# DLRM tower: new PE step order for the MLP layers between Gram parts, and later, chunked loading of the first-layer pair weights

A Trainium2 kernel in raw Bass, reviewed for correctness before it was run.

## The reference

~~~python
import numpy as np
import jax
import jax.numpy as jnp
def _softmax(x, axis=-1):
    return jax.nn.softmax(x, axis=axis)
def _gelu(x):
    return jax.nn.gelu(x, approximate=True)
def _silu(x):
    return jax.nn.silu(x)
def _sigmoid(x):
    return jax.nn.sigmoid(x)
def _layernorm(x, axis=-1, eps=1e-05):
    m = jnp.mean(x, axis=axis, keepdims=True)
    v = jnp.var(x, axis=axis, keepdims=True)
    return (x - m) / jnp.sqrt(v + eps)
def _scatter_add(tgt, idx, src, axis=0):
    return tgt.at[idx].add(src)
def _segment_sum(src, seg, n):
    return jax.ops.segment_sum(src, seg, n)
kernel_name = 'mk_dlrm_tower_d1_rec_r8_a03df4'
def setup_inputs(seed: int=0):
    np.random.seed(seed)
    _w = jnp.asarray
    def _rec_inputs():
        import jax
        import jax.numpy as jnp
        _tk = jax.random.key(seed)
        ids = jnp.stack([jax.random.randint(jax.random.fold_in(_tk, 200 + f), (512,), 0, v, jnp.int32) for f, v in enumerate([125000, 1000, 12500, 12500, 1250, 12500, 1250, 1000, 1000, 1000, 1000, 1000, 12500, 1000, 1000, 1000, 1250, 12500, 1000, 1250, 1250, 1250, 12500, 12500, 12500, 1000])], axis=1)
        tbl_0 = 0.05 * jax.random.normal(jax.random.fold_in(_tk, 500 + 0), (125000, 128), jnp.float32)
        tbl_1 = 0.05 * jax.random.normal(jax.random.fold_in(_tk, 500 + 1), (1000, 128), jnp.float32)
        tbl_2 = 0.05 * jax.random.normal(jax.random.fold_in(_tk, 500 + 2), (12500, 128), jnp.float32)
        tbl_3 = 0.05 * jax.random.normal(jax.random.fold_in(_tk, 500 + 3), (12500, 128), jnp.float32)
        tbl_4 = 0.05 * jax.random.normal(jax.random.fold_in(_tk, 500 + 4), (1250, 128), jnp.float32)
        tbl_5 = 0.05 * jax.random.normal(jax.random.fold_in(_tk, 500 + 5), (12500, 128), jnp.float32)
        tbl_6 = 0.05 * jax.random.normal(jax.random.fold_in(_tk, 500 + 6), (1250, 128), jnp.float32)
        tbl_7 = 0.05 * jax.random.normal(jax.random.fold_in(_tk, 500 + 7), (1000, 128), jnp.float32)
        tbl_8 = 0.05 * jax.random.normal(jax.random.fold_in(_tk, 500 + 8), (1000, 128), jnp.float32)
        tbl_9 = 0.05 * jax.random.normal(jax.random.fold_in(_tk, 500 + 9), (1000, 128), jnp.float32)
        tbl_10 = 0.05 * jax.random.normal(jax.random.fold_in(_tk, 500 + 10), (1000, 128), jnp.float32)
        tbl_11 = 0.05 * jax.random.normal(jax.random.fold_in(_tk, 500 + 11), (1000, 128), jnp.float32)
        tbl_12 = 0.05 * jax.random.normal(jax.random.fold_in(_tk, 500 + 12), (12500, 128), jnp.float32)
        tbl_13 = 0.05 * jax.random.normal(jax.random.fold_in(_tk, 500 + 13), (1000, 128), jnp.float32)
        tbl_14 = 0.05 * jax.random.normal(jax.random.fold_in(_tk, 500 + 14), (1000, 128), jnp.float32)
        tbl_15 = 0.05 * jax.random.normal(jax.random.fold_in(_tk, 500 + 15), (1000, 128), jnp.float32)
        tbl_16 = 0.05 * jax.random.normal(jax.random.fold_in(_tk, 500 + 16), (1250, 128), jnp.float32)
        tbl_17 = 0.05 * jax.random.normal(jax.random.fold_in(_tk, 500 + 17), (12500, 128), jnp.float32)
        tbl_18 = 0.05 * jax.random.normal(jax.random.fold_in(_tk, 500 + 18), (1000, 128), jnp.float32)
        tbl_19 = 0.05 * jax.random.normal(jax.random.fold_in(_tk, 500 + 19), (1250, 128), jnp.float32)
        tbl_20 = 0.05 * jax.random.normal(jax.random.fold_in(_tk, 500 + 20), (1250, 128), jnp.float32)
        tbl_21 = 0.05 * jax.random.normal(jax.random.fold_in(_tk, 500 + 21), (1250, 128), jnp.float32)
        tbl_22 = 0.05 * jax.random.normal(jax.random.fold_in(_tk, 500 + 22), (12500, 128), jnp.float32)
        tbl_23 = 0.05 * jax.random.normal(jax.random.fold_in(_tk, 500 + 23), (12500, 128), jnp.float32)
        tbl_24 = 0.05 * jax.random.normal(jax.random.fold_in(_tk, 500 + 24), (12500, 128), jnp.float32)
        tbl_25 = 0.05 * jax.random.normal(jax.random.fold_in(_tk, 500 + 25), (1000, 128), jnp.float32)
        _rk = jax.random.fold_in(_tk, 7)
        r_dense_features = -0.000520686 + 1.00062 * jax.random.normal(jax.random.fold_in(_rk, 101), (512, 128), jnp.float32)
        W_top1 = 0.0405887 * jax.random.normal(jax.random.fold_in(_tk, 801), (607, 512), jnp.float32)
        W_top2 = 0.0441942 * jax.random.normal(jax.random.fold_in(_tk, 802), (512, 256), jnp.float32)
        W_top3 = 0.0625 * jax.random.normal(jax.random.fold_in(_tk, 803), (256, 1), jnp.float32)
        b_top1 = jnp.zeros((512,), jnp.float32)
        b_top2 = jnp.zeros((256,), jnp.float32)
        return (r_dense_features, ids, tbl_0, tbl_1, tbl_2, tbl_3, tbl_4, tbl_5, tbl_6, tbl_7, tbl_8, tbl_9, tbl_10, tbl_11, tbl_12, tbl_13, tbl_14, tbl_15, tbl_16, tbl_17, tbl_18, tbl_19, tbl_20, tbl_21, tbl_22, tbl_23, tbl_24, tbl_25, W_top1, b_top1, W_top2, b_top2, W_top3)
    r_dense_features, ids, tbl_0, tbl_1, tbl_2, tbl_3, tbl_4, tbl_5, tbl_6, tbl_7, tbl_8, tbl_9, tbl_10, tbl_11, tbl_12, tbl_13, tbl_14, tbl_15, tbl_16, tbl_17, tbl_18, tbl_19, tbl_20, tbl_21, tbl_22, tbl_23, tbl_24, tbl_25, W_top1, b_top1, W_top2, b_top2, W_top3 = _rec_inputs()
    def _L0_rec_setup():
        import jax, jax.numpy as jnp
        import numpy as np
        F = 26
        N = F + 1
        _TRIU_I, _TRIU_J = np.triu_indices(N, k=1)
        key = jax.random.key(seed)
        k1, k2 = jax.random.split(key)
        B, D = (2048, 128)
        dense_features = jax.random.normal(k1, (B, D), dtype=jnp.float32)
        sparse_features = jax.random.normal(k2, (B, F, D), dtype=jnp.float32)
        return {'dense_features': dense_features, 'sparse_features': sparse_features}
    _L0_rec_all = _L0_rec_setup()
    _L0_rec_in = {k: v for k, v in _L0_rec_all.items() if k in ()}
    del _L0_rec_all
    return {'r_dense_features': r_dense_features, 'ids': ids, 'tbl_0': tbl_0, 'tbl_1': tbl_1, 'tbl_2': tbl_2, 'tbl_3': tbl_3, 'tbl_4': tbl_4, 'tbl_5': tbl_5, 'tbl_6': tbl_6, 'tbl_7': tbl_7, 'tbl_8': tbl_8, 'tbl_9': tbl_9, 'tbl_10': tbl_10, 'tbl_11': tbl_11, 'tbl_12': tbl_12, 'tbl_13': tbl_13, 'tbl_14': tbl_14, 'tbl_15': tbl_15, 'tbl_16': tbl_16, 'tbl_17': tbl_17, 'tbl_18': tbl_18, 'tbl_19': tbl_19, 'tbl_20': tbl_20, 'tbl_21': tbl_21, 'tbl_22': tbl_22, 'tbl_23': tbl_23, 'tbl_24': tbl_24, 'tbl_25': tbl_25, 'W_top1': W_top1, 'b_top1': b_top1, 'W_top2': W_top2, 'b_top2': b_top2, 'W_top3': W_top3}
def reference(r_dense_features, ids, tbl_0, tbl_1, tbl_2, tbl_3, tbl_4, tbl_5, tbl_6, tbl_7, tbl_8, tbl_9, tbl_10, tbl_11, tbl_12, tbl_13, tbl_14, tbl_15, tbl_16, tbl_17, tbl_18, tbl_19, tbl_20, tbl_21, tbl_22, tbl_23, tbl_24, tbl_25, W_top1, b_top1, W_top2, b_top2, W_top3):
    import jax
    import jax.numpy as jnp
    def _L0_rec_ref(dense_features, sparse_features):
        import jax, jax.numpy as jnp
        import numpy as np
        F = 26
        N = F + 1
        _TRIU_I, _TRIU_J = np.triu_indices(N, k=1)
        combined = jnp.concatenate([dense_features[:, None, :], sparse_features], axis=1)
        interactions = jnp.einsum('bnd,bmd->bnm', combined, combined)
        interactions_flat = interactions[:, _TRIU_I, _TRIU_J]
        return jnp.concatenate([dense_features, interactions_flat], axis=1)
    e = jnp.stack([tbl_0[ids[:, 0]], tbl_1[ids[:, 1]], tbl_2[ids[:, 2]], tbl_3[ids[:, 3]], tbl_4[ids[:, 4]], tbl_5[ids[:, 5]], tbl_6[ids[:, 6]], tbl_7[ids[:, 7]], tbl_8[ids[:, 8]], tbl_9[ids[:, 9]], tbl_10[ids[:, 10]], tbl_11[ids[:, 11]], tbl_12[ids[:, 12]], tbl_13[ids[:, 13]], tbl_14[ids[:, 14]], tbl_15[ids[:, 15]], tbl_16[ids[:, 16]], tbl_17[ids[:, 17]], tbl_18[ids[:, 18]], tbl_19[ids[:, 19]], tbl_20[ids[:, 20]], tbl_21[ids[:, 21]], tbl_22[ids[:, 22]], tbl_23[ids[:, 23]], tbl_24[ids[:, 24]], tbl_25[ids[:, 25]]], axis=1)
    z = _L0_rec_ref(r_dense_features, e)
    z = z.reshape(z.shape[0], -1)
    h = jnp.concatenate([z, r_dense_features], axis=1)
    h = jnp.maximum(h @ W_top1 + b_top1, 0.0)
    h = jnp.maximum(h @ W_top2 + b_top2, 0.0)
    y = h @ W_top3
    return y
_drawn_inputs = setup_inputs
def setup_inputs(seed=0):
    import zlib
    import numpy as np
    out = dict(_drawn_inputs(seed))
    spreads = {'b_top1': (0.0, 0.1), 'b_top2': (0.0, 0.1)}
    factors = {}
    for name, (base, spread) in spreads.items():
        noise = np.random.default_rng([zlib.crc32(name.encode()), seed]).standard_normal(out[name].shape)
        drawn = base * np.exp(spread * noise) if base else spread * noise
        out[name] = jnp.asarray(drawn.astype(out[name].dtype))
    for name, factor in factors.items():
        out[name] = (out[name] * factor).astype(out[name].dtype)
    return out
~~~

## The kernel before

This version passed the check below.

~~~python
from contextlib import ExitStack
import concourse.bass as bass
from concourse import mybir
ALU = mybir.AluOpType
ACT = mybir.ActivationFunctionType
F32 = mybir.dt.float32
F32R = mybir.dt.float32r
I32 = mybir.dt.int32
P = 128
QUAD = 32
TABLES = 26
FEATURES = TABLES + 1
H1, H2 = 512, 256
M1, M2 = H1 // P, H2 // P
ONEHOT = [1, 7, 8, 9, 10, 11, 13, 14]
GATHERED = [f for f in range(TABLES) if f not in ONEHOT]
SLOTS = [0] + [f + 1 for f in GATHERED] + [f + 1 for f in ONEHOT] + [0]
DENSE_AGAIN = FEATURES
FIRST_ONEHOT = 1 + len(GATHERED)
PER_GROUP = 4
GROUPS = -(-len(GATHERED) // PER_GROUP)
RING = 8
TBL_P = 125
TBL_RING = 3
VEC_RING = 8
ACT_EVERY = 5
ACT_RING = 4
LENGTH = {"dense": 9, "onehot": 35, "group": 4, "gram": 17, "l1": 11, "l2": 9, "l3": 4}
GATHER, START, LANDING = 10.4, 72, 50
WARM_UP = 14
COUPLES = TABLES // 2
CHUNKS = -(-COUPLES // 4)
BLOCK = 4
GRAM_ROWS = (BLOCK - 1) * QUAD + FEATURES + 1
PART = 8
PARTS = P // (PART * BLOCK)
def pair_row(a, b):
    i, j = min(a, b), max(a, b)
    return P + i * FEATURES - i * (i + 1) // 2 + j - i - 1
def takes_second(slot, u):
    if slot == 0 or slot == DENSE_AGAIN:
        return slot == DENSE_AGAIN
    v, second = divmod(slot - 1, 2)
    return bool(second) if v > u else not second
def pe_order(tiles):
    order, clock = [], START
    groups = [("group", t, g) for t in range(tiles) for g in range(GROUPS)]
    landing = {(t, g): LANDING + GATHER * (t * len(GATHERED) + min((g + 1) * PER_GROUP, len(GATHERED)))
               for _, t, g in groups}
    def run(step):
        nonlocal clock
        order.append(step)
        clock += LENGTH[step[0]]
        while groups and landing[groups[0][1:]] <= clock:
            order.append(groups.pop(0))
            clock += LENGTH["group"]
    for h in range(len(ONEHOT)):
        run(("onehot", h, 0))
        if h == 0:
            run(("dense", 0, 0))
    layers = []
    for t in range(tiles):
        while layers and landing[t, GROUPS - 1] > clock:
            run(layers.pop(0))
        while groups and groups[0][1] <= t:
            clock = max(clock, landing[groups[0][1:]])
            run(groups.pop(0))
        for k in range(PARTS):
            run(("gram", t, k))
            for _ in range(-(-len(layers) // (PARTS - k))):
                run(layers.pop(0))
        layers = [("l1", t, m) for m in range(M1)] + [("l2", t, m) for m in range(M2)] + [("l3", t, 0)]
    for step in layers:
        run(step)
    return order
def dlrm_tower_kernel(nc, dense, ids, ids_rows, tables, w_pairs, w_dense, w_top2, columns, second, out):
    B = dense.shape[0]
    TILES = B // P
    NH = len(ONEHOT)
    DEPTH = tables[ONEHOT[0]].shape[0] // TBL_P
    order = pe_order(TILES)
    units = [s for s in order if s[0] in ("dense", "group", "l3")]
    unit_of = {s: n for n, s in enumerate(units)}
    act_tiles = [n for n in range(NH * DEPTH) if n % ACT_EVERY == ACT_EVERY - 1]
    vec_tiles = [n for n in range(NH * DEPTH) if n % ACT_EVERY != ACT_EVERY - 1]
    def group_tables(g):
        return range(g * PER_GROUP, min((g + 1) * PER_GROUP, len(GATHERED)))
    ctx = ExitStack()
    with ctx:
        def sb(name, shape, dt=F32):
            return ctx.enter_context(nc.sbuf_tensor(name, shape, dt))
        def pb(name, shape, dt=F32):
            return ctx.enter_context(nc.psum_tensor(name, shape, dt))
        def sem(name):
            return ctx.enter_context(nc.semaphore(name))
        feat = sb("feat", [P, B, QUAD])
        dense_rows = sb("dense_rows", [P, TILES, P])
        dense_t = sb("dense_t", [P, B])
        rows = sb("rows", [P, RING, PER_GROUP, P])
        ids_sb = sb("ids_sb", [P, TILES, TABLES], I32)
        ident = sb("ident", [P, P])
        ids_all = sb("ids_all", [P, NH, B], I32)
        row_no_i = sb("row_no_i", [P, DEPTH], I32)
        row_no = sb("row_no", [P, DEPTH])
        minus_row_no = sb("minus_row_no", [P, DEPTH])
        tbl = sb("tbl", [P, TBL_RING, DEPTH, P])
        tbl_hi = sb("tbl_hi", [P, TBL_RING, DEPTH, P], F32R)
        tbl_lo = sb("tbl_lo", [P, TBL_RING, DEPTH, P], F32R)
        vec_onehot = sb("vec_onehot", [P, VEC_RING, B], F32R)
        act_onehot = sb("act_onehot", [P, ACT_RING, B], F32R)
        distance = sb("distance", [P, 2, B])
        w1 = sb("w1", [P, CHUNKS, H1])
        wd2 = sb("wd2", [P, 2, H1])
        wd = wd2[:, 0, :]
        y = wd2[0:1, 1, :]
        w2 = sb("w2", [P, M1, H2])
        columns_sb = sb("columns_sb", [P, M2 + M1 + M2])
        w3, b1, b2 = columns_sb[:, 0:M2], columns_sb[:, M2:M2 + M1], columns_sb[:, M2 + M1:]
        second_sb = sb("second_sb", [P, CHUNKS, PART], I32)
        pairs = sb("pairs", [P, 2, CHUNKS, P])
        h1 = sb("h1", [P, M1, P])
        h2 = sb("h2", [P, M2, P])
        unit_ps = [pb(f"unit_ps{i}", [P, B]) for i in range(2)]
        gram_ps = [pb(f"gram_ps{i}", [P, PART, P]) for i in range(2)]
        mlp_ps = [pb(f"mlp_ps{i}", [P, 4, P]) for i in range(2)]
        rows_landed = [sem(f"rows_landed{r}") for r in range(RING)]
        ids_landed = sem("ids_landed")
        ids_all_landed = [sem(f"ids_all_landed{h}") for h in range(NH)]
        dense_landed = sem("dense_landed")
        tbl_landed = [sem(f"tbl_landed{r}") for r in range(TBL_RING)]
        w1_landed = sem("w1_landed")
        wd_landed = sem("wd_landed")
        w2_landed = sem("w2_landed")
        columns_landed = sem("columns_landed")
        second_landed = sem("second_landed")
        ident_zeroed = sem("ident_zeroed")
        ident_ready = sem("ident_ready")
        iota_ready = sem("iota_ready")
        row_no_ready = sem("row_no_ready")
        pads_zeroed = sem("pads_zeroed")
        pairs_zeroed = sem("pairs_zeroed")
        wd_ready = sem("wd_ready")
        unit_ready = sem("unit_ready")
        unit_stored = sem("unit_stored")
        product_ready = sem("product_ready")
        product_stored = sem("product_stored")
        tbl_hi_ready = sem("tbl_hi_ready")
        tbl_lo_ready = sem("tbl_lo_ready")
        vec_onehot_ready = sem("vec_onehot_ready")
        vec_onehot_used = sem("vec_onehot_used")
        distance_ready = sem("distance_ready")
        act_onehot_ready = sem("act_onehot_ready")
        act_onehot_used = sem("act_onehot_used")
        gram_ready = sem("gram_ready")
        first_stored = sem("first_stored")
        second_stored = sem("second_stored")
        l1_ready = sem("l1_ready")
        h1_stored = sem("h1_stored")
        l2_ready = sem("l2_ready")
        h2_stored = sem("h2_stored")
        out_written = sem("out_written")
        block = ctx.enter_context(nc.Block())
        def halves(h):
            return [slice(0, DEPTH // 2), slice(DEPTH // 2, DEPTH)] if h == 0 else [slice(0, DEPTH)]
        def released(tiles, i, used):
            if tiles[i] % DEPTH == DEPTH - 1:
                return product_ready, tiles[i] // DEPTH + 1
            return used, sum(n % DEPTH != DEPTH - 1 for n in tiles[:i + 1])
        def product_bank(h):
            return gram_ps[h % 2][:, 0:B // P, :].rearrange("p a x -> p (a x)")
        def couple_parts(s, which, part, t):
            lo = s * QUAD + part * PART
            for q in range(4):
                n = len(range(q, COUPLES, 4))
                c0 = s * TABLES + 2 * q + which
                src = gram_ps[part % 2][QUAD * s:QUAD * s + FEATURES + 1, :, c0:c0 + 8 * (n - 1) + 1:8]
                dst = pairs[QUAD * q:QUAD * q + FEATURES + 1, t % 2, 0:n, lo:lo + PART]
                yield dst, src.rearrange("p x c -> p c x"), second_sb[QUAD * q:QUAD * q + FEATURES + 1, 0:n, :]
        @block.sync
        def _(sp):
            def load_table(h):
                if h >= TBL_RING:
                    sp.wait_ge(tbl_lo_ready, h - TBL_RING + 2)
                src = tables[ONEHOT[h]].rearrange("(p k) d -> p k d", k=DEPTH)
                even = TBL_P // 16 * 16
                sp.dma_start(tbl[0:even, h % TBL_RING, :, :], src[0:even]).then_inc(tbl_landed[h % TBL_RING], 16)
                sp.dma_start(tbl[even:TBL_P, h % TBL_RING, :, :], src[even:TBL_P]).then_inc(tbl_landed[h % TBL_RING], 16)
            def load_ids(h):
                sp.dma_start(ids_all[:, h, :], ids_rows[h:h + 1, :].broadcast_to((P, B)))\
                    .then_inc(ids_all_landed[h], 16)
            sp.dma_start(ids_sb[:, :, :], ids.rearrange("p (t f) -> p t f", t=TILES)).then_inc(ids_landed, 16)
            load_table(0)
            load_ids(0)
            load_table(1)
            load_ids(1)
            sp.dma_start(dense_rows[:, :, :], dense.rearrange("(t p) d -> p t d", p=P)).then_inc(dense_landed, 16)
            for h in range(2, NH):
                load_table(h)
                load_ids(h)
            sp.dma_start(second_sb[:, :, :], second.rearrange("p (c x) -> p c x", c=CHUNKS)).then_inc(second_landed, 16)
            sp.dma_start(wd2[:, :, :], w_dense.rearrange("(a p) n -> p a n", p=P)).then_inc(wd_landed, 16)
            sp.dma_start(w1[:, :, :], w_pairs.rearrange("p (c n) -> p c n", n=H1)).then_inc(w1_landed, 16)
            sp.dma_start(w2[:, :, :], w_top2.rearrange("(k p) n -> p k n", p=P)).then_inc(w2_landed, 16)
            sp.dma_start(columns_sb[:, :], columns).then_inc(columns_landed, 16)
            sp.wait_ge(unit_stored, len(units))
            sp.dma_start(out.rearrange("(a b) n -> a (b n)", a=1), y[:, :]).then_inc(out_written, 16)
            sp.wait_ge(out_written, 16)
        @block.gpsimd
        def _(pool):
            nc.gpsimd.memset(ident[:, :], 0.0).then_inc(ident_zeroed, 1)
            nc.gpsimd.iota(row_no_i[:, :], [[1, DEPTH]], base=0, channel_multiplier=DEPTH).then_inc(iota_ready, 1)
            pool.wait_ge(ident_zeroed, 1)
            nc.gpsimd.affine_select(out=ident[:, :], in_=ident[:, :], compare_op=ALU.not_equal, fill=1.0,
                                    base=0, pattern=[[-1, P]], channel_multiplier=1).then_inc(ident_ready, 1)
            pool.wait_ge(ids_landed, 16)
            for n in range(TILES * GROUPS):
                t, g = divmod(n, GROUPS)
                if n >= RING:
                    pool.wait_ge(unit_ready, unit_of[("group",) + divmod(n - RING, GROUPS)] + 1)
                for k, i in enumerate(group_tables(g)):
                    f = GATHERED[i]
                    nc.gpsimd.indirect_dma_start(
                        out=rows[:, n % RING, k, :], out_offset=None, in_=tables[f],
                        in_offset=bass.IndirectOffsetOnAxis(ap=ids_sb[:, t, f:f + 1], axis=0),
                    ).then_inc(rows_landed[n % RING], 16)
        @block.scalar
        def _(act):
            def table_hi(h):
                act.wait_ge(tbl_landed[h % TBL_RING], 32 * (h // TBL_RING + 1))
                if h >= TBL_RING:
                    act.wait_ge(product_ready, h - TBL_RING + 1)
                for ks in halves(h):
                    nc.scalar.activation(tbl_hi[0:TBL_P, h % TBL_RING, ks, :], tbl[0:TBL_P, h % TBL_RING, ks, :],
                                         ACT.Copy).then_inc(tbl_hi_ready, 1)
            def onehot_tiles(h):
                if h == 0:
                    act.wait_ge(row_no_ready, 2)
                act.wait_ge(ids_all_landed[h], 16)
                mine = [(i, n % DEPTH) for i, n in enumerate(act_tiles) if n // DEPTH == h]
                for i, k in mine:
                    if i >= 2:
                        act.wait_ge(act_onehot_ready, i - 1)
                    nc.scalar.activation(distance[0:TBL_P, i % 2, :], ids_all[0:TBL_P, h, :], ACT.Square,
                                         bias=minus_row_no[0:TBL_P, k:k + 1]).then_inc(distance_ready, 1)
                for i, k in mine:
                    if i >= ACT_RING:
                        act.wait_ge(*released(act_tiles, i - ACT_RING, act_onehot_used))
                    act.wait_ge(distance_ready, i + 1)
                    nc.scalar.activation(act_onehot[0:TBL_P, i % ACT_RING, :], distance[0:TBL_P, i % 2, :], ACT.Relu,
                                         bias=1.0, scale=-1.0).then_inc(act_onehot_ready, 1)
            table_hi(0)
            onehot_tiles(0)
            table_hi(1)
            for step in order:
                kind, a, b = step
                if kind == "onehot":
                    if a + 1 < NH:
                        onehot_tiles(a + 1)
                    if a + 2 < NH:
                        table_hi(a + 2)
                    act.wait_ge(product_ready, a + 1)
                    nc.scalar.activation(feat[:, :, FIRST_ONEHOT + a], product_bank(a), ACT.Copy)\
                        .then_inc(product_stored, 1)
                elif kind in ("dense", "group"):
                    ps = unit_ps[unit_of[step] % 2]
                    act.wait_ge(unit_ready, unit_of[step] + 1)
                    if kind == "dense":
                        nc.scalar.activation(dense_t[:, :].rearrange("p (t s x) -> p t s x", t=TILES, s=BLOCK),
                                             ps[:, :].rearrange("p (t x s) -> p t s x", t=TILES, s=BLOCK), ACT.Copy)
                        nc.scalar.activation(feat[:, :, 0], ps[:, :], ACT.Copy)
                        last = nc.scalar.activation(feat[:, :, DENSE_AGAIN], ps[:, :], ACT.Copy)
                    else:
                        n, s = len(group_tables(b)), 1 + group_tables(b)[0]
                        last = nc.scalar.activation(feat[:, a * P:(a + 1) * P, s:s + n],
                                                    ps[:, 0:n * P].rearrange("p (k x) -> p x k", x=P), ACT.Copy)
                    last.then_inc(unit_stored, 1)
                elif kind == "gram":
                    act.wait_ge(gram_ready, PARTS * a + b + 1)
                    if a == 0 and b == 0:
                        act.wait_ge(pairs_zeroed, 1)
                    if a >= 2 and b == 0:
                        act.wait_ge(l1_ready, M1 * (a - 1))
                    for s in range(4):
                        for dst, src, _ in couple_parts(s, 0, b, a):
                            last = nc.scalar.activation(dst, src, ACT.Copy)
                        last.then_inc(first_stored, 1)
                elif kind == "l1":
                    act.wait_ge(l1_ready, M1 * a + b + 1)
                    if a == 0 and b == 0:
                        act.wait_ge(columns_landed, 16)
                    if a and b == 0:
                        act.wait_ge(l2_ready, M2 * a)
                    nc.scalar.activation(h1[:, b, :], mlp_ps[b % 2][:, 0, :], ACT.Relu, bias=b1[:, b:b + 1])\
                        .then_inc(h1_stored, 1)
                elif kind == "l2":
                    act.wait_ge(l2_ready, M2 * a + b + 1)
                    if a and b == 0:
                        act.wait_ge(unit_ready, unit_of["l3", a - 1, 0] + 1)
                    nc.scalar.activation(h2[:, b, :], mlp_ps[b % 2][:, 1, :], ACT.Relu, bias=b2[:, b:b + 1])\
                        .then_inc(h2_stored, 1)
                elif kind == "l3":
                    act.wait_ge(unit_ready, unit_of[step] + 1)
                    if a == 0:
                        act.wait_ge(wd_ready, 1)
                    nc.scalar.activation(y[:, a * P:(a + 1) * P].rearrange("p (x s) -> p s x", s=BLOCK),
                                         unit_ps[unit_of[step] % 2][0:1, 0:P].rearrange("p (s x) -> p s x", s=BLOCK),
                                         ACT.Copy).then_inc(unit_stored, 1)
        @block.vector
        def _(dve):
            dve.wait_ge(iota_ready, 1)
            nc.vector.tensor_copy(row_no[:, :], row_no_i[:, :]).then_inc(row_no_ready, 1)
            nc.vector.tensor_scalar(minus_row_no[:, :], row_no_i[:, :], -1.0, None, ALU.mult).then_inc(row_no_ready, 1)
            nc.vector.memset(pairs[:, :, :, :], 0.0).then_inc(pairs_zeroed, 1)
            nc.vector.memset(feat[:, :, FEATURES + 1:QUAD], 0.0).then_inc(pads_zeroed, 1)
            dve.wait_ge(row_no_ready, 2)
            for h in range(NH):
                if h >= TBL_RING:
                    dve.wait_ge(product_ready, h - TBL_RING + 1)
                for c, ks in enumerate(halves(h)):
                    dve.wait_ge(tbl_hi_ready, h + 1 + min(h, 1) + c)
                    nc.vector.tensor_tensor(tbl_lo[0:TBL_P, h % TBL_RING, ks, :], tbl[0:TBL_P, h % TBL_RING, ks, :],
                                            tbl_hi[0:TBL_P, h % TBL_RING, ks, :].bitcast(F32), ALU.subtract)\
                        .then_inc(tbl_lo_ready, 1)
                    dve.wait_ge(ids_all_landed[h], 16)
                    for i, n in enumerate(vec_tiles):
                        k = n % DEPTH
                        if n // DEPTH != h or not ks.start <= k < ks.stop:
                            continue
                        if i >= VEC_RING:
                            dve.wait_ge(*released(vec_tiles, i - VEC_RING, vec_onehot_used))
                        nc.vector.tensor_scalar(vec_onehot[0:TBL_P, i % VEC_RING, :], ids_all[0:TBL_P, h, :],
                                                row_no[0:TBL_P, k:k + 1], None, ALU.is_equal)\
                            .then_inc(vec_onehot_ready, 1)
            dve.wait_ge(wd_landed, 16)
            nc.vector.tensor_tensor(wd[:, :], wd2[:, 0, :], wd2[:, 1, :], ALU.add).then_inc(wd_ready, 1)
            dve.wait_ge(second_landed, 16)
            for t in range(TILES):
                for part in range(PARTS):
                    for s in range(4):
                        dve.wait_ge(first_stored, 4 * (PARTS * t + part) + s + 1)
                        for dst, src, mask in couple_parts(s, 1, part, t):
                            last = nc.vector.copy_predicated(dst, mask, src)
                    last.then_inc(second_stored, 1)
        @block.tensor
        def _(pe):
            pe.wait_ge(ident_ready, 1)
            for _ in range(WARM_UP):
                nc.tensor.matmul(unit_ps[0][:, 0:P], ident[:, :], ident[:, :], start=True, stop=True)
            def bank(step):
                u = unit_of[step]
                if u >= 2:
                    pe.wait_ge(unit_stored, u - 1)
                return unit_ps[u % 2]
            def dense_unit():
                pe.wait_ge(dense_landed, 16)
                ps = bank(("dense", 0, 0))
                for t in range(TILES):
                    last = nc.tensor.transpose(ps[:, t * P:(t + 1) * P], dense_rows[:, t, :], ident[:, :])
                last.then_inc(unit_ready, 1)
            def group(t, g):
                n = t * GROUPS + g
                ps = bank(("group", t, g))
                pe.wait_ge(rows_landed[n % RING],
                           sum(16 * len(group_tables(m % GROUPS)) for m in range(n % RING, n + 1, RING)))
                for k in range(len(group_tables(g))):
                    last = nc.tensor.transpose(ps[:, k * P:(k + 1) * P], rows[:, n % RING, k, :], ident[:, :])
                last.then_inc(unit_ready, 1)
            def onehot_product(h):
                if h >= 2:
                    pe.wait_ge(product_stored, h - 1)
                for k in range(DEPTH):
                    if k in (ks.start for ks in halves(h)):
                        pe.wait_ge(tbl_lo_ready, h + 1 + min(h, 1) + k // (DEPTH // 2))
                    n = h * DEPTH + k
                    if n in act_tiles:
                        i = act_tiles.index(n)
                        pe.wait_ge(act_onehot_ready, i + 1)
                        tile, used = act_onehot[0:TBL_P, i % ACT_RING, :], act_onehot_used
                    else:
                        i = vec_tiles.index(n)
                        pe.wait_ge(vec_onehot_ready, i + 1)
                        tile, used = vec_onehot[0:TBL_P, i % VEC_RING, :], vec_onehot_used
                    nc.tensor.matmul(product_bank(h), tbl_hi[0:TBL_P, h % TBL_RING, k, :], tile,
                                     start=(k == 0), stop=False)
                    nc.tensor.matmul(product_bank(h), tbl_lo[0:TBL_P, h % TBL_RING, k, :], tile,
                                     start=False, stop=(k == DEPTH - 1))\
                        .then_inc(product_ready if k == DEPTH - 1 else used, 1)
            def gram(t, part):
                n = PARTS * t + part
                if part == 0:
                    if t == 0:
                        pe.wait_ge(pads_zeroed, 1)
                        pe.wait_ge(product_stored, NH)
                    pe.wait_ge(unit_stored, unit_of["group", t, GROUPS - 1] + 1)
                if n >= 2:
                    pe.wait_ge(second_stored, n - 1)
                for x in range(PART):
                    b = t * P + (part * PART + x) * BLOCK
                    last = nc.tensor.matmul(gram_ps[part % 2][0:GRAM_ROWS, x, 0:BLOCK * TABLES],
                                            feat[:, b:b + BLOCK, :].rearrange("p s f -> p (s f)")[:, 0:GRAM_ROWS],
                                            feat[:, b:b + BLOCK, 1:FEATURES], start=True, stop=True)
                last.then_inc(gram_ready, 1)
            def layer1(t, m):
                if t == 0 and m == 0:
                    pe.wait_ge(w1_landed, 16)
                    pe.wait_ge(wd_ready, 1)
                if t and m < 2:
                    pe.wait_ge(h2_stored, M2 * (t - 1) + m + 1)
                if m >= 2:
                    pe.wait_ge(h1_stored, M1 * t + m - 1)
                ps = mlp_ps[m % 2][:, 0, :]
                nc.tensor.matmul(ps, wd[:, m * P:(m + 1) * P], dense_t[:, t * P:(t + 1) * P], start=True, stop=False)
                if m == 0:
                    pe.wait_ge(second_stored, PARTS * (t + 1))
                for c in range(CHUNKS):
                    k = QUAD * min(4, COUPLES - 4 * c)
                    last = nc.tensor.matmul(ps, w1[0:k, c, m * P:(m + 1) * P], pairs[0:k, t % 2, c, :],
                                            start=False, stop=(c == CHUNKS - 1))
                last.then_inc(l1_ready, 1)
            def layer2(t, m):
                if t == 0 and m == 0:
                    pe.wait_ge(w2_landed, 16)
                for k in range(M1):
                    if m == 0:
                        pe.wait_ge(h1_stored, M1 * t + max(k + 1, M1 - 1))
                    last = nc.tensor.matmul(mlp_ps[m % 2][:, 1, :], w2[:, k, m * P:(m + 1) * P], h1[:, k, :],
                                            start=(k == 0), stop=(k == M1 - 1))
                last.then_inc(l2_ready, 1)
            def layer3(t):
                ps = bank(("l3", t, 0))
                for k in range(M2):
                    pe.wait_ge(h2_stored, M2 * t + k + 1)
                    last = nc.tensor.matmul(ps[0:1, 0:P], w3[:, k:k + 1], h2[:, k, :],
                                            start=(k == 0), stop=(k == M2 - 1))
                last.then_inc(unit_ready, 1)
            for kind, a, b in order:
                if kind == "dense":
                    dense_unit()
                elif kind == "group":
                    group(a, b)
                elif kind == "onehot":
                    onehot_product(a)
                elif kind == "gram":
                    gram(a, b)
                elif kind == "l1":
                    layer1(a, b)
                elif kind == "l2":
                    layer2(a, b)
                elif kind == "l3":
                    layer3(a)
def kernel(**inputs):
    import numpy as np
    from concourse import bacc
    from concourse.bass_utils import run_bass_kernel_spmd
    nc = bacc.Bacc("TRN2", target_bir_lowering=False, num_devices=1)
    arrays = {}
    def arg(name, a):
        a = np.ascontiguousarray(a)
        arrays[name] = a
        return nc.dram_tensor(name, a.shape, mybir.dt.from_np(a.dtype), kind="ExternalInput").ap()
    given = {k: np.asarray(v) for k, v in inputs.items()}
    B = given["ids"].shape[0]
    w_top1 = given["W_top1"]
    w_pairs = np.zeros((P, CHUNKS, H1), w_top1.dtype)
    second = np.zeros((P, CHUNKS, PART), np.int32)
    for u in range(COUPLES):
        c, q = divmod(u, 4)
        for slot in range(FEATURES + 1):
            other = 1 + 2 * u + int(takes_second(slot, u))
            second[QUAD * q + slot, c] = takes_second(slot, u)
            if slot != 2 + 2 * u:
                w_pairs[QUAD * q + slot, c] = w_top1[pair_row(SLOTS[slot], SLOTS[other])]
    dense = arg("dense", given["r_dense_features"])
    ids = arg("ids", given["ids"].reshape(B // P, P, TABLES).transpose(1, 0, 2).reshape(P, -1))
    ids_rows = arg("ids_rows", given["ids"].T[ONEHOT])
    tables = [arg(f"tbl_{f}_dram", given[f"tbl_{f}"]) for f in range(TABLES)]
    args = [
        arg("w_pairs", w_pairs.reshape(P, -1)),
        arg("w_dense", np.concatenate([w_top1[:P], w_top1[-P:]])),
        arg("w_top2", given["W_top2"]),
        arg("columns", np.concatenate([given[k].reshape(-1, P).T for k in ("W_top3", "b_top1", "b_top2")], axis=1)),
        arg("second", second.reshape(P, -1)),
    ]
    out = nc.dram_tensor("out", (B, 1), F32, kind="ExternalOutput").ap()
    dlrm_tower_kernel(nc, dense, ids, ids_rows, tables, *args, out)
    r = run_bass_kernel_spmd(nc, [arrays], core_ids=[0])
    return r.results[0]["out"]
~~~

## The change

The PE order is rebuilt so that the `l1` steps of a tile that are still left when the next tile's Gram parts start sit at fixed places between those parts, and `l2` comes after the last part. `l3` of a tile moves one tile later, so that it does not wait straight behind `l2` for the ScalarE evacuation. At the tail the last tile's first `l1` goes ahead of the outstanding `l3`. The `w1` load is held back until most one-hot products are done and is split into one DMA per chunk, so that it does not compete with table loads and gathers.

~~~diff
--- before.py
+++ after.py
@@ -66,12 +66,15 @@
             clock = max(clock, landing[groups[0][1:]])
             run(groups.pop(0))
         for k in range(PARTS):
             run(("gram", t, k))
-            for _ in range(-(-len(layers) // (PARTS - k))):
+            while layers and (k == PARTS - 1 or layers[0][0] == "l3" or
+                              layers[0][0] == "l1" and layers[0][2] < (1, 3, 4)[k]):
                 run(layers.pop(0))
-        layers = [("l1", t, m) for m in range(M1)] + [("l2", t, m) for m in range(M2)] + [("l3", t, 0)]
-    for step in layers:
+        last_l3 = [("l3", t - 1, 0)] if t else []
+        layers = last_l3 + [("l1", t, m) for m in range(M1)] + [("l2", t, m) for m in range(M2)]
+    layers[0:2] = layers[1::-1]
+    for step in layers + [("l3", tiles - 1, 0)]:
         run(step)
     return order
 def dlrm_tower_kernel(nc, dense, ids, ids_rows, tables, w_pairs, w_dense, w_top2, columns, second, out):
     B = dense.shape[0]
@@ -198,9 +201,11 @@
                 load_table(h)
                 load_ids(h)
             sp.dma_start(second_sb[:, :, :], second.rearrange("p (c x) -> p c x", c=CHUNKS)).then_inc(second_landed, 16)
             sp.dma_start(wd2[:, :, :], w_dense.rearrange("(a p) n -> p a n", p=P)).then_inc(wd_landed, 16)
-            sp.dma_start(w1[:, :, :], w_pairs.rearrange("p (c n) -> p c n", n=H1)).then_inc(w1_landed, 16)
+            sp.wait_ge(product_ready, NH - 2)
+            for c in range(CHUNKS):
+                sp.dma_start(w1[:, c, :], w_pairs[:, c * H1:(c + 1) * H1]).then_inc(w1_landed, 16)
             sp.dma_start(w2[:, :, :], w_top2.rearrange("(k p) n -> p k n", p=P)).then_inc(w2_landed, 16)
             sp.dma_start(columns_sb[:, :], columns).then_inc(columns_landed, 16)
             sp.wait_ge(unit_stored, len(units))
             sp.dma_start(out.rearrange("(a b) n -> a (b n)", a=1), y[:, :]).then_inc(out_written, 16)
@@ -401,9 +406,9 @@
                                             feat[:, b:b + BLOCK, 1:FEATURES], start=True, stop=True)
                 last.then_inc(gram_ready, 1)
             def layer1(t, m):
                 if t == 0 and m == 0:
-                    pe.wait_ge(w1_landed, 16)
+                    pe.wait_ge(w1_landed, 16 * CHUNKS)
                     pe.wait_ge(wd_ready, 1)
                 if t and m < 2:
                     pe.wait_ge(h2_stored, M2 * (t - 1) + m + 1)
                 if m >= 2:
~~~

## The check

The check is the build for the chip, then a run in the instruction-level simulator with its race detector on. The run must end, and the outputs must be finite and agree with the reference within bounds. The ways it can end:

A. it passes
B. a data race: two accesses to the same memory (SBUF, PSUM or DRAM) that nothing orders, a PSUM bank conflict among them
C. a semaphore race: a wait that different increments can meet, or an increment or clear that is not ordered with a wait and can change what the wait sees
D. deadlock or hang: instructions wait on each other for ever, whether the build finds the cycle, the simulator stops, or the run times out
E. NaN or inf turns up in an output or on the way
F. wrong values: finite, but they differ from the reference by more than the check allows
G. a read of memory that was never written or still holds another tile's data, or an access out of bounds
H. the build refuses the kernel: no space, an operand or instruction that the hardware rules do not allow, or a check of the builder such as low-precision accumulation
I. the chip stops the program with an error

## The review, before the run

Sizes: `TILES`=4, `GROUPS`=5, `PARTS`=4, `M1`=4, `M2`=2, `CHUNKS`=4, `NH`=8, `DEPTH`=8. PE and ACT both walk `order`. A deadlock between these two therefore needs a PE wait on an ACT step that is not earlier, or an ACT wait on a PE step that is later.

**Generated order.** The `l1` and `l2` steps of tile t-1 are drained in iteration t, because `k == PARTS - 1` empties the list. That test also short-circuits before `(1, 3, 4)[k]` can be indexed with 3.
- Iteration 1 gives gram(1,0), l1(0,0), gram(1,1), l1(0,1), l1(0,2), gram(1,2), l1(0,3), gram(1,3), l2(0,0), l2(0,1).
- From t=1 the next list is l3(t-1), four `l1`, two `l2`.
- By the cost table the clock at t=3 is about 773, while `landing[3, 4]` is 798.8. So l3(1) and some of l1(2,·) run before gram(3,0), still in list order.
- The tail is l1(3,0), l3(2), l1(3,1..3), l2(3,0..1), l3(3). `layers[1::-1]` yields exactly the first two entries reversed. Every step appears once.

**h2.** ACT overwrites it at l2(a,0) after `unit_ready, unit_of["l3", a - 1, 0] + 1`. l3(a-1) precedes l2(a,0) everywhere, the swapped tail included, so there is no cycle and no overwrite before the read. This was the most exposed buffer, since `l3` moved.

**h1.** ACT waits for `l2_ready, M2 * a` before l1(a,0). Both l2(a-1) steps are drained one iteration earlier. Safe.

**mlp_ps banks** (two, each shared by `l1` slot 0 and `l2` slot 1):
- l1(t,0) and l1(t,1) wait for `h2_stored, M2 * (t - 1) + m + 1`, so ACT has finished l2(t-1,m) in that bank. In the tail l1(3,0) needs `h2_stored` ≥ 5 without help from l3(2), and that wait is explicit.
- l1(t,2) and l1(t,3) wait for `h1_stored` 4t+1 and 4t+2.
- l2(t,0) starts only at 4t+3, and its k=3 waits for 4t+4, which covers bank 1 for l2(t,1).
- No accumulation group is interleaved with another in one bank.

**unit_ps.** Unit u waits for `unit_stored` ≥ u-1. `unit_of` comes from the new `order`, and ACT stores units in that order. There are 25 units, matching SP's final wait on `len(units)`. Pool's ring wait and the wait in `gram` also look up `unit_of`, so they follow the move.

**pairs** (two slots). gram(a,0) on ACT waits for `l1_ready, M1 * (a - 1)`. All l1(a-2) are drained in iteration a-1, before gram(a,0). DVE's later write follows through `first_stored`. PE reads after `second_stored, PARTS * (t + 1)`, which depends only on earlier Gram steps.

**gram_ps.** `second_stored, n - 1` is unchanged, and all Gram parts keep their relative order.

**w1.** Four DMAs write disjoint `w1[:, c, :]` from matching column slices. Each adds 16, and the only wait is `16 * CHUNKS` = 64, the full total, so no partial count can satisfy it.

**New SP wait.** `product_ready` ≥ 6 needs tables and ids that SP issued earlier. DVE's `second_landed` and `wd_landed` loads also come before the wait. `w1`, `w2` and `columns` are first needed at l1(0,0) or later, after all eight products. PE alone increments `product_ready`, in order. No cycle.

**y over wd2.** ACT waits for `wd_ready` at l3(0), the first `l3`. The output DMA waits for all units. Safe.

**w3.** PE has no direct wait on `columns_landed`. It is ordered through ACT's wait at l1(0,0) and then `h2_stored`, as before.

Numerics, layouts, SBUF and PSUM sizes are untouched. The least trusted place is the tail swap together with the delayed `l3`, and the waits above close both.

A 94%, B 2%, C 1%, D 2%, E 0%, F 0.5%, G 0%, H 0.5%, I 0%.

Forecast: A

## The result

The version passed the check.

## Which parts matter

Each of these was run through the same check:

- the change without its part at lines 70 to 73 (from `for _ in range(-(-len(layers) // (PARTS - k))):`) of the kernel before: passed the check
- the change without its part at lines 202 to 202 (from `sp.dma_start(w1[:, :, :], w_pairs.rearrange("p (c n) -> p c n", n=H1))`) of the kernel before: deadlocked ("DeadlockException: Deadlock detected! / simulate(): machine quiescent with 17 timeline(s) still parked — deadlock: /   core 0 I-1054: parked on SemWait { wait: SyncWait { sync_type: semaphore, id: 145, ant_name: Some("first_stored"), wait_mode: sem_ge_imm, wait_value: Some(21), wait_reg: None }, receive_overhead_ns: 7 }")
- the change without its part at lines 405 to 405 (from `pe.wait_ge(w1_landed, 16)`) of the kernel before: failed with a semaphore race ("SemaphoreRace: PE (I-1615) waits for semaphore $121 w1_landed >= 16, which can be met by SP (I-86) (incremented it to 16) and also by SP (I-89) (incremented it to 64): on hardware the wait may pass after either.")

## Why

**The two halves of the change.** The run without the `pe_order` edit passed. So the earlier order works with the late, chunked `w1` load, and the full run shows that the new order works too. The two `w1` edits stand or fall together: leaving out either one failed.

**`w1_landed`.** The new loop issues four DMAs, each with `.then_inc(w1_landed, 16)`, into disjoint slices `w1[:, c, :]`. The only waiter is PE in `layer1`, with `pe.wait_ge(w1_landed, 16 * CHUNKS)`, which is 64. That is the total, so only the landing of all four can meet it.

With the old wait of 16 against four DMAs, the detector reported a semaphore race: SP I-86 brings the count to 16 and I-89 to 64, and either meets the wait. The Trainium skill, page "DMA: Bandwidth & Descriptors", says that when two DMAs in flight share one semaphore, a wait meant for the earlier one can pass before it has fully landed, because the later one's increments fill the count.

With the wait of 64 against the single old DMA, the semaphore stops at 16 and the run deadlocked. In `order`, PE does gram(1,0) and then l1(0,0), where it waits for 64. ACT stores gram(1,0), which brings `first_stored` to 4·5 = 20, and then waits at l1(0,0) for `l1_ready` ≥ 1, which PE would give. DVE has finished tile 1, part 0 and waits at part 1, s = 0 for 4·5 + 0 + 1 = 21, which ACT would give. The message prints that DVE wait; the PE and ACT waits are read from the code.

**The new SP gate.** `sp.wait_ge(product_ready, NH - 2)` waits for six products. All eight table and id loads are issued above it, as are `second_sb` and `wd2`. Nothing below it (`w1`, `w2`, `columns_sb`) is read before l1(0,0), which follows all eight products in `order`. A gate above the load of table 5 would have stopped PE and SP on each other (not run).

**`h2` and the later l3.** From tile 1 on, ACT writes h2 of tile a only after `unit_ready, unit_of["l3", a - 1, 0] + 1`. With l3 one tile later, l3(a-1) still precedes l2(a,0), in the swapped tail as well: l1(3,0), l3(2), l1(3,1) to l1(3,3), l2(3,0), l2(3,1), l3(3).

The margin is finite. If l3(a-1) came after l1(a+1,0), PE would wait there for `h2_stored` from ACT's l2(a,0). That step would in turn wait for l3(a-1), which lies later on PE (not run).

**`mlp_ps`.** In the tail, l1(3,0) no longer has l3(2) in front of it. Its own wait, `pe.wait_ge(h2_stored, M2 * (t - 1) + m + 1)`, is 5, so ACT has read l2(2,0) out of bank 0 first.

**`unit_ps`.** There are 1 + 20 + 4 = 25 units, numbered by `unit_of` from the same `order` that PE and ACT walk. Pool's ring wait and the wait in `gram` look up that table too, so moving l3 shifts every count together.

**`pairs`.** ACT's `l1_ready, M1 * (a - 1)` before gram(a,0) needs all l1 of tile a-2. The `k == PARTS - 1` clause empties the list within tile a-1, so these are always earlier in `order`.

**Not settled.** No run removed the tail swap, the l3 delay or the SP gate alone. Their safety rests on the code and on the full pass.

## On a chip

The pass says nothing of speed: `GATHER`, `START`, `LANDING` and `LENGTH` are fixed estimates in the code, and whether holding back `w1` relieves the table loads and gathers must be measured. The code guards each step with a semaphore, so a wrong estimate should cost time and not values; the Trainium skill, page "DMA: Bandwidth & Descriptors", says that DMAs of all issuing engines share the same 16 DMA engines.

## The review in hindsight

The forecast was right. The step that decided it for `w1` was matching increments against the wait: "Each adds 16, and the only wait is `16 * CHUNKS` = 64, the full total, so no partial count can satisfy it." Both failing runs confirm that line, one with too few increments and one with too low a wait. For the reorder it was the `h2` check that l3(a-1) precedes l2(a,0), "the swapped tail included".

One figure is off. "By the cost table the clock at t=3 is about 773" counts all twenty groups, but with the printed landing times the last two groups of tile 3 have not been run by then. The sum is 72 + 289 + 204 + 72 + 128 = 765. Both figures are below 798.8, so the conclusion that l3(1) and some l1 steps run before gram(3,0) holds.

## What to carry to other kernels

When one DMA is split into several on one semaphore, change the wait to the full total in the same edit: the old smaller wait was a semaphore race here, and the new total against the old single DMA was a deadlock. A deadlock message may print a wait two steps away from the starved one, so count the printed value back to a step and follow the chain to the semaphore that cannot rise. When a shared step list is reordered, derive every unit count from that list, and check each buffer's overwrite wait against the new positions, tail included.
